# A change to a kernel

A Trainium2 kernel in raw Bass. Each change is traced through the code before it is run; then its result is given, and at the end why.

## The inputs

From the reference program:

~~~python
kernel_name = 'mk_seq_postln_d2_jaxref_r8_0048f4'
~~~

The reference program's inputs, by name, type and shape:

~~~text
L0_attn_x: float32 [2, 1024, 128]
L0_attn_w_q: float32 [128, 1024]
L0_attn_w_kv: float32 [128, 2048]
L0_attn_w_out: float32 [1024, 128]
L0_attn_b_out: float32 [128]
L0_attn_scale: float32 [1, 16, 1, 1]
L0_ffn_gate_w: float32 [8, 128]
L0_ffn_wg: float32 [8, 512, 128]
L0_ffn_wu: float32 [8, 512, 128]
L0_ffn_wd: float32 [8, 128, 512]
L1_attn_a_log: float32 [128, 16]
L1_attn_b: float32 [128, 16]
L1_attn_c: float32 [128, 16]
L1_attn_dt_w: float32 [128, 128]
L1_attn_dt_b: float32 [128]
L1_attn_conv_w: float32 [128, 1, 3]
L1_attn_conv_b: float32 [128]
L1_ffn_router_w: float32 [8, 128]
L1_ffn_w_fc: float32 [8, 512, 128]
L1_ffn_w_proj: float32 [8, 128, 512]
L1_ffn_shared_fc: float32 [512, 128]
L1_ffn_shared_proj: float32 [128, 512]
~~~

## The kernel

This version passes the check below. Parts that the changes do not touch are left out, as marked.

~~~python
import concourse.bass as bass
from concourse import mybir
from contextlib import ExitStack
F32 = mybir.dt.float32
F16 = mybir.dt.float16
BF16 = mybir.dt.bfloat16
U32 = mybir.dt.uint32
ALU = mybir.AluOpType
ACT = mybir.ActivationFunctionType
AX = mybir.AxisListType.X
P = 128
B, S, D = 2, 1024, 128
T = B * S
NT = T // P
H, DH = 16, 64
QKV = 3 * DH
E = 8
FF = 512
NC = FF // P
DS = 16
EPS = 1e-5
def high(ap):
    return ap.bitcast(BF16)
def wait(eng, sem, count):
    if not isinstance(count, int) or count > 0:
        eng.wait_ge(sem, count)
SLOTS = 16
QW = 256
KT = 4
PB = 5
LAG = 3
PJ = 8
VW = 130
STK = 5 * DH
WCH = 4
TB = NT // B
TILES = 23
NORM_I, PLACE_I = 5, 6
EARLY_ROWS_AT = 7
EARLY_TURN_AT = (16, 17)
EARLY_LOGITS_AT = (18, 19, 20)
CONSTANTS_I = 2
CONSTANTS_AT = (2, 3, 9, 11, 12, 14, 18)
SCATTER_AT = ((11, 12, 14, 18, 19, 25, 27, 28, 30), (2, 3, 9, 11, 12, 14, 18))
TAIL = 32
RESIDUAL_AT = 14
POOL_LO = (1, 15)
GROUP_AT = (0, 3, 5, 7)
SUM_AT = (1, 4, 6, 8)
VALUE_AT = (2, 4, 6, 10)
VALUE_LOW_AT = (5, 8, 13, 15)
NORM_AT = (4, 6, 8, 10)
TURN_AT = (6, 7, 9, 10, 11, 12, 13, 14)
OUT_TURN_AT = (24, 25, 31, 32, 35, 36, 37, 40)
OUT_AT = (41, 44, 47, 50, 57, 59, 61, 63)
UP_HIGH_AT = (18, 26)
UP_LOW_AT = (20, 28)
def low_count(n, pool):
    mine = [k for k in range(SLOTS) if (k in POOL_LO) == pool]
    return n // SLOTS * len(mine) + sum(k <= n % SLOTS for k in mine)
def proj_slot(j):
    return GROUP_AT[j // 2] + j % 2
def tp_slot(j):
    return TURN_AT[j]
def at_slot(place, s, n=PJ):
    return next((j for j in range(n) if place(j) == s), None)
def before(place, s, n=PJ):
    return sum(place(j) < s for j in range(n))
def turn_slot(u):
    return OUT_TURN_AT[u]
def out_slot(u):
    return OUT_AT[u]
def out_unit(s, place):
    for back in (0, 1):
        if (u := at_slot(place, s + 2 * SLOTS * back)) is not None:
            return back, u
    return None
def out_before(s, place):
    return before(place, s) + before(place, s + 2 * SLOTS) - PJ
CHUNK = 6
CHUNKS = 4
def chunk_tiles(c):
    return slice(CHUNK * c, min(CHUNK * c + CHUNK, TILES))
def sorted_rows(t):
    return t["w_or_rows"][:, 0:TILES * 2 * D].rearrange("p (j c) -> p j c", j=TILES)
def load_offsets(nc, t, ph, chunks=range(CHUNKS)):
    for c in chunks:
        _, values = nc.values_load_multi_w_load_instructions(
            t["at_w"][0:1, ph % 2, chunk_tiles(c)], engines=[mybir.EngineType.PE], min_val=0, max_val=(E - 1) * P,
            skip_runtime_bounds_check_because="the number of an expert was clamped to E - 1 before")
        for i, value in enumerate(values):
            t["weight_at"][ph, CHUNK * c + i] = value
class Semaphores:
    def __init__(self, nc, tag):
        self.nc, self.tag, self.made = nc, tag, []
    def __call__(self, name):
        self.made.append(self.nc.alloc_semaphore(name=f"{name}_{self.tag}"))
        return self.made[-1]
    def end(self):
        self.nc.clear_and_free_semaphores(self.made)
        self.nc.all_engine_barrier()
class Constants:
    def __init__(self, nc, t, io, sb, sem):
        self.t, self.io = t, io
        self.al, self.ab, self.na, self.en, self.ln, self.mxa, self.bb, self.cc = (
            sb("c_" + n, [P, DS], F32) for n in ("al", "ab", "na", "en", "ln", "mxa", "bb", "cc"))
        self.int_iota = sb("int_iota", [P, TILES], mybir.dt.int32)
        self.s_loaded, self.s_down, self.s_zero, self.s_cleared, self.s_made, self.s_sum, self.s_exp = (
            sem(n) for n in ("c_loaded", "c_down", "c_zero", "c_cleared", "c_made", "c_sum", "c_exp"))
# ... lines 110 to 125 left out
    def clear(self, eng):
        eng.memset(self.t["zero"][:, :], 0.0).then_inc(self.s_zero, 1)
# ... lines 128 to 146 left out
    def vector(self, eng):
        t, s_sum = self.t, self.s_sum
        eng.wait_ge(self.s_loaded, 16 * 9)
        eng.tensor_scalar(self.na[:, :], self.al[:, :], -1.0, None, ALU.mult).then_inc(s_sum, 1)
        eng.scalar_tensor_tensor(out=t["bc"][:, :], in0=self.bb[:, :], scalar=DT_RANGE / 2, in1=self.cc[:, :], op0=ALU.mult,
                                 op1=ALU.mult).then_inc(s_sum, 1)
        eng.tensor_scalar(self.mxa[:, :], self.al[:, :], 0.0, None, ALU.max).then_inc(s_sum, 1)
        eng.wait_ge(s_sum, 3)
        eng.tensor_tensor(self.ab[:, :], self.al[:, :], self.na[:, :], ALU.min).then_inc(s_sum, 1)
    def vector_ended(self, eng):
        t, s_sum = self.t, self.s_sum
        eng.wait_ge(self.s_exp, 2)
        eng.tensor_tensor(self.na[:, :], self.mxa[:, :], self.ln[:, :], ALU.add).then_inc(s_sum, 1)
        eng.wait_ge(s_sum, 5)
        eng.tensor_scalar(t["A_step"][:, :], self.na[:, :], -DT_RANGE / 2, None, ALU.mult).then_inc(s_sum, 1)
        eng.tensor_scalar(t["A_least"][:, :], self.na[:, :], -DT_MIN - DT_RANGE / 2, None, ALU.mult).then_inc(s_sum, 1)
        eng.tensor_scalar(t["dtb_half"][:, :], t["dtb"][:, :], 0.5, None, ALU.mult).then_inc(s_sum, 1)
    def scalar(self, eng):
        eng.wait_ge(self.s_sum, 4)
        eng.activation(self.en[:, :], self.ab[:, :], ACT.Exp).then_inc(self.s_exp, 1)
        eng.wait_ge(self.s_exp, 1)
        eng.activation(self.ln[:, :], self.en[:, :], ACT.Ln, bias=1.0).then_inc(self.s_exp, 1)
def attention(nc, io, t):
    es = ExitStack()
    sem = Semaphores(nc, "at")
    def sb(name, shape, dt):
        return es.enter_context(nc.sbuf_tensor(name, shape, dt))
    def ps(name, shape, dt):
        return es.enter_context(nc.psum_tensor(name, shape, dt))
    with es:
# ... lines 177 to 184 left out
        raw = sb("raw", [P, 4, 4, QKV], F32)
        sq = sb("sq", [P, 2, 4, 2, DH], F32)
        ss = sb("ss", [P, 2, 4, 2], F32)
        rn = sb("rn", [P, 2, 4, 2], F32)
        nrm = sb("nrm", [P, 2, 4, 2, DH], F32)
        stk = sb("stk", [P, 4, 4, STK], F16)
        QK = sb("QK", [P, 2, 3, T], F16)
        V = sb("V", [P, 2, NT, VW], F16)
        Pr = sb("Pr", [P, PB, KT, QW], F32)
        Pl = sb("Pl", [P, PB, KT, QW], F16)
        rden = sb("rden", [P, 4, 2], F32)
        Ob = sb("Ob", [P, NT, 2 * DH], F32)
        OT = sb("OT", [P, PJ, 2, P], F32)
        half = t["half"]
        bout = sb("bout", [P, D], F32)
        w_f32 = QK[:, 1, :, :].rearrange("p k t -> p (k t)").bitcast(F32)
        xT_f32 = Pr[:, 0:2, :, :].rearrange("p a b c -> p (a b c)")
        ss2 = sb("ss2", [P, 2, 4, 2], F32)
        wst = sb("wst", [P, 2 * FF], F32)
        SC = [ps(f"SC{i}", [P, KT, QW], F32) for i in range(2)]
        OP = [ps(f"OP{i}", [P, 512], F32) for i in range(2)]
# ... lines 206 to 231 left out
        s_v_low = sem("s_v_low")
        s_qk_high = sem("s_qk_high")
        s_k_copied = sem("s_k_copied")
        s_qk_low = sem("s_qk_low")
# ... lines 236 to 265 left out
        tiles, cum, base = (sb(n, [P, E], F32) for n in ("tiles0", "cum0", "base0"))
# ... lines 267 to 283 left out
        def heads(eng, emit, constants=None):
            for s in range(2 * SLOTS):
                emit(0, s)
            for i in range(1, H // 2):
                for s in range(2 * SLOTS):
                    emit(i, s)
            for s in range(TAIL):
                emit(H // 2, s)
                if s == SLOTS // 2 and constants:
                    constants(eng)
        def token_tile(h, v):
            return TB * (h // TB) + v % TB
        def head_of(h, v):
            return 2 * (h % TB) + v // TB
        def projection_bank(h, j):
            return OP[0] if isinstance(h, int) and h == 0 and j % 2 else M0
        def chunk(c):
            return slice(c * H * QKV // WCH, (c + 1) * H * QKV // WCH)
        def out_bank(i, u):
            return SC[0][:, 0, :] if isinstance(i, int) and i == H // 2 - 1 and u % 2 else M0[:, 0:2 * P]
        def ended(i):
            return isinstance(i, int) and i == H // 2
        def prepares(i, s):
            return not (isinstance(i, int) and 2 * i + s // SLOTS >= H - 1)
        def started(i, back):
            return not (isinstance(i, int) and i - back < 0)
        def exists(i, back):
            return started(i, back) and not (ended(i) and not back)
        @block.sync
        def _(eng):
            for c in range(WCH):
                eng.dma_start(w_f32[:, chunk(c)], io["wqkv"][:, chunk(c)]).then_inc(s_w_loaded[c], 16)
                if c == 0:
                    for m in range(2):
                        cs = slice(S * m, S * m + S)
                        eng.dma_start(xT_f32[:, cs], io["xT"][:, cs]).then_inc(s_x_loaded[m], 16)
                    eng.dma_start(scl[:, :], io["scale"].partition_broadcast(P)).then_inc(s_loaded["scl"], 16)
# ... lines 321 to 324 left out
            def load(i):
                wait(eng, s_up_low, 2 * i)
                eng.dma_start(wst[:, :], io["up0"][:, bass.ds(2 * FF * i, 2 * FF)]).then_inc(s_up_loaded, 16)
# ... lines 328 to 337 left out
        def _(eng):
            ident16, ident32 = t["ident16"], t["ident32"]
            def m0_free(h, j, i, s, here=0):
                wait(eng, s_squares, 8 * h + j)
                wait(eng, s_out_added, 8 * i + out_before(s + here, out_slot))
            def m1_free(h, j, i, s, here=0):
                wait(eng, s_turned_read_vector, 4 if h else (j + 1) // 2)
                wait(eng, s_turned_read_scalar, 8 * h - 4 + j if h else j // 2)
                wait(eng, s_out_turned_read, 8 * i + out_before(s + here, turn_slot))
            def proj(h, j):
                for r in range(2):
                    tile, hd = token_tile(h, 2 * j + r), head_of(h, 2 * j + r)
                    out = projection_bank(h, j)[:, QKV * r:QKV * r + QKV]
                    hi, lo = xT_hi[:, P * tile:P * tile + P], xT_lo[:, P * tile:P * tile + P]
                    wh, wl = w_hi[:, QKV * hd:QKV * hd + QKV], w_lo[:, QKV * hd:QKV * hd + QKV]
                    eng.matmul(out, hi, wh, start=True, stop=False)
                    eng.matmul(out, hi, wl, start=False, stop=False)
                    mm = eng.matmul(out, lo, wh, start=False, stop=True)
                mm.then_inc(s_projected, 1)
            def transposes(h, j):
                g = j // 2
                wait(eng, s_qk_high, 4 * h + g + 1)
                wait(eng, s_k_copied, 4 * h + g + 1)
                wait(eng, s_qk_low, 4 * h + g + 1)
                m1 = M1[:, :].bitcast(F16)
                for kind in range(3):
                    at = (0, 2 * DH, 3 * DH)[kind]
                    for r in range(2):
                        mm = eng.transpose(m1[:, (2 * kind + r) * P:(2 * kind + r + 1) * P],
                                           stk[:, g, 2 * (j % 2) + r, at:at + P], ident16[:, :])
                mm.then_inc(s_turned, 1)
            def scores(i, s):
                n, h, b = 32 * i + s, 2 * i + s // SLOTS, s // SLOTS
                s %= SLOTS
                bat, q, kh = s // 8, s % 8 // 2, s % 2
                if s == 0:
                    wait(eng, s_turned_read_vector, 4)
                    wait(eng, s_turned_read_scalar, 8 * h + 4)
                wait(eng, s_exps, n - 1)
                for kt in range(KT):
                    key = bat * S + (kh * KT + kt) * P
                    rhs = QK[:, b, 0, bat * S + q * QW:bat * S + q * QW + QW]
                    out = SC[s % 2][:, kt, :]
                    eng.matmul(out, QK[:, b, 1, key:key + P], rhs, start=True, stop=False)
                    mm = eng.matmul(out, QK[:, b, 2, key:key + P], rhs, start=False, stop=True)
                mm.then_inc(s_scores, 1)
            def av(i, s):
                n, h, b = 32 * i + s, 2 * i + s // SLOTS, s // SLOTS
                s %= SLOTS
                bat, kh, u = s // 8, s % 2, s // 2
                pool = s in POOL_LO
                wait(eng, s_low_probs_pool if pool else s_low_probs, low_count(n, pool))
                if s == 0:
                    wait(eng, s_v_high, 4 * h + 4)
                    wait(eng, s_v_low, 4 * h + 4)
                if kh == 0:
                    wait(eng, s_outputs, 16 * i + 8 * b + u - 1)
                for kt in range(KT):
                    tile = bat * 8 + kh * KT + kt
                    for r in range(2):
                        hi = high(Pr[:, n % PB, kt, P * r:P * r + P])[:, 1::2]
                        lo = Pl[:, n % PB, kt, P * r:P * r + P]
                        at = (DH + 1) * r
                        first = kh == 0 and kt == 0 and r == 0
                        last = kh == 1 and kt == KT - 1 and r == 1
                        eng.matmul(OP[u % 2][:, at:at + 65], hi, V[:, b, tile, 0:65],
                                   start=first, stop=False, skip_group_check=True)
                        eng.matmul(OP[u % 2][:, at:at + 64], hi, V[:, b, tile, 65:129],
                                   start=False, stop=False, skip_group_check=True)
                        mm = eng.matmul(OP[u % 2][:, at:at + 65], lo, V[:, b, tile, 0:65],
                                        start=False, stop=last, skip_group_check=True)
                mm.then_inc(s_av_products, 1)
            def out_transposes(i, u):
                wait(eng, s_outputs, 16 * i + 8 * (u // 4) + 4 + u % 4 + 1)
                for r in range(2):
                    mm = eng.transpose(M1[:, P * r:P * r + P], Ob[:, 2 * u + r, :], ident32[:, :])
                mm.then_inc(s_out_turned, 1)
            def out_product(i, u):
                wait(eng, s_out_turned_read, 8 * i + u + 1)
                for r in range(2):
                    pair = (2 * i + u // 4) % TB
                    mm = eng.matmul(out_bank(i, u)[:, P * r:P * r + P], OT[:, u, r, :],
                                    wo[:, D * pair:D * pair + D], start=True, stop=True)
                mm.then_inc(s_out_product, 1)
            def early(i, s):
# ... lines 423 to 432 left out
                if i == NORM_I and s in EARLY_LOGITS_AT:
# ... lines 434 to 438 left out
                    for k in range(3 * n, min(3 * n + 3, TB)):
                        mm = eng.matmul(M1[:, E * k:E * k + E], xT0[k // 4][:, P * (k % 4):P * (k % 4) + P], t["gate"][:, :], start=True,
                                        stop=True)
                    mm.then_inc(s_logits, 1)
                if (i, s) == (PLACE_I, 1):
# ... lines 444 to 446 left out
                    mask, n = t["mask"][:, 0, :], (TB + 1) * E
                    eng.matmul(M1[:, 0:n], t["tri16"][:, :], mask, start=True, stop=False, skip_group_check=True)
                    for k in range(1, TB + 1):
                        mm = eng.matmul(M1[:, E * k:n], t["ones16"][:, :], mask[:, 0:n - E * k], start=False,
                                        stop=k == TB, skip_group_check=True)
                    mm.then_inc(s_ranks, 1)
            def slot(i, s):
                h, sh = 2 * i + s // SLOTS, s % SLOTS
                pj, tp = before(proj_slot, sh), before(tp_slot, sh)
                if not prepares(i, s):
                    pj, tp = (0, 0) if ended(i) or s >= SLOTS else (pj, tp)
                nh = H if not prepares(i, s) else h + 1
                if isinstance(i, int) and i == 0 and s == SLOTS:
                    eng.wait_ge(s_w_low, WCH)
# ... lines 461 to 471 left out
                if (x := out_unit(s, out_slot)) and exists(i, x[0]):
                    if ended(i):
                        wait(eng, s_exps, 2 * SLOTS * (H // 2))
                        wait(eng, s_out_added, 8 * i + out_before(s, out_slot) - 1)
                    else:
                        m0_free(nh, pj, i, s)
                    out_product(i - x[0], x[1])
# ... lines 479 to 505 left out
        def _(eng):
            def read_proj(h, hb, j):
                J, G, g, b = 8 * h + j, 4 * h + j // 2, j // 2, j // 2 % 2
                r = 2 * (j % 2)
                wait(eng, s_projected, J + 1)
                if j % 2 == 0:
                    wait(eng, s_normalized, G - 3)
                    wait(eng, s_v_low, G - 3)
                    wait(eng, s_square_sums, G - 1)
                m0 = projection_bank(h, j)[:, 0:2 * QKV].rearrange("p (r c) -> p r c", r=2)
                eng.activation(raw[:, g, r:r + 2, :], m0, ACT.Copy).then_inc(s_raw_read, 1)
                eng.activation(sq[:, b, r:r + 2, :, :], m0[:, :, 0:2 * DH].rearrange("p r (k d) -> p r k d", k=2),
                               ACT.Square).then_inc(s_squares, 1)
            def high_values(h, hb, g):
                wait(eng, s_raw_read, 8 * h + 2 * g + 2)
                wait(eng, s_av_products, SLOTS * (h - 1))
                eng.activation(V[:, hb, 4 * g:4 * g + 4, 0:DH], raw[:, g, :, 2 * DH:QKV], ACT.Copy).then_inc(
                    s_v_high, 1)
            def read_transposes(h, hb, j):
                wait(eng, s_turned, 8 * h + j + 1)
                eng.activation(QK[:, hb, :, 2 * P * j:2 * P * j + 2 * P],
                               M1[:, :].bitcast(F16)[:, 0:6 * P].rearrange("p (k c) -> p k c", k=3),
                               ACT.Copy).then_inc(s_turned_read_scalar, 1)
            def read_out_transposes(i, u):
                wait(eng, s_out_turned, 8 * i + u + 1)
                eng.activation(OT[:, u, :, :], M1[:, 0:2 * P].rearrange("p (r c) -> p r c", r=2), ACT.Copy).then_inc(
                    s_out_turned_read, 1)
            def exps(i, s):
                n, hd = 32 * i + s, head_of(2 * i + s // SLOTS, s % SLOTS)
                if n == 0:
                    eng.wait_ge(s_head_scale, 1)
                wait(eng, s_scores, n + 1)
                wait(eng, s_av_products, n - PB + 1)
                eng.activation(Pr[:, n % PB, :, :], SC[s % 2][:, :, :], ACT.Exp,
                               bias=nesc[:, hd:hd + 1], scale=esc[:, hd:hd + 1]).then_inc(s_exps, 1)
            def early(i, s):
# ... lines 542 to 570 left out
            def high_up(i, c):
                wait(eng, s_up_loaded, 16 * i + 16)
                eng.activation(t["w0h"][i][:, FF * c:FF * c + FF], wst[:, FF * c:FF * c + FF],
                               ACT.Copy).then_inc(s_up_high, 1)
            def prepare(h, hb, s):
                if (j := at_slot(proj_slot, s)) is not None:
                    read_proj(h, hb, j)
                if (g := at_slot(VALUE_AT.__getitem__, s, 4)) is not None:
                    high_values(h, hb, g)
                if (j := at_slot(tp_slot, s)) is not None:
                    read_transposes(h, hb, j)
            for m in range(2):
                cs = slice(S * m, S * m + S)
                eng.wait_ge(s_x_loaded[m], 16)
                eng.activation(xT_hi[:, cs], xT_f32[:, cs], ACT.Copy).then_inc(s_x_high, 1)
# ... lines 586 to 600 left out
        def _(eng):
            def square_sums(h, hb, g):
                G, b = 4 * h + g, g % 2
                wait(eng, s_squares, 8 * h + 2 * g + 2)
                eng.tensor_reduce(ss[:, b, :, :], sq[:, b, :, :, :], AX, ALU.add).then_inc(s_square_sums, 1)
                wait(eng, s_square_sums, G + 1)
                wait(eng, s_inverse_norms, G - 1)
                eng.tensor_scalar(ss2[:, b, :, :], ss[:, b, :, :], 1e-24, None, ALU.max).then_inc(s_clamped, 1)
            def normalize(h, hb, g):
                G, b = 4 * h + g, g % 2
                wait(eng, s_inverse_norms, G + 1)
                wait(eng, s_raw_read, 8 * h + 2 * g + 2)
                wait(eng, s_qk_high, G - 1)
                wait(eng, s_qk_low, G - 1)
                qk = raw[:, g, :, 0:2 * DH].rearrange("p t (k d) -> p t k d", k=2)
                eng.tensor_tensor(nrm[:, b, :, :, :], qk, rn[:, b, :, :].unsqueeze(3).to_broadcast([P, 4, 2, DH]),
                                  ALU.mult).then_inc(s_normalized, 1)
            def high_parts(h, hb, g):
                G, b = 4 * h + g, g % 2
                wait(eng, s_normalized, G + 1)
                wait(eng, s_turned, 8 * (h - 1) + 2 * g + 2)
                out = stk[:, g, :, 0:4 * DH].rearrange("p t (k x) -> p t k x", k=2)[:, :, :, 0:DH]
                eng.tensor_copy(out, nrm[:, b, :, :, :]).then_inc(s_qk_high, 1)
            def copy_keys(h, hb, g):
                G, b = 4 * h + g, g % 2
                wait(eng, s_turned, 8 * (h - 1) + 2 * g + 2)
                eng.tensor_copy(stk[:, g, :, 4 * DH:5 * DH], nrm[:, b, :, 1, :]).then_inc(s_k_copied, 1)
            def read_transposes(h, hb, j):
                wait(eng, s_turned, 8 * h + j + 1)
                eng.tensor_copy(QK[:, hb, :, 2 * P * j:2 * P * j + 2 * P].bitcast(U32),
                                M1[:, 0:3 * P].bitcast(U32).rearrange("p (k c) -> p k c", k=3)).then_inc(
                                    s_turned_read_vector, 1)
            def low_probs(i, s):
                n = 32 * i + s
                wait(eng, s_exps, n + 1)
                wait(eng, s_av_products, n - PB + 1)
                pr = Pr[:, n % PB, :, :].rearrange("p a b -> p (a b)")
                eng.tensor_tensor(Pl[:, n % PB, :, :].rearrange("p a b -> p (a b)"), pr, high(pr)[:, 1::2],
                                  ALU.subtract).then_inc(s_low_probs, 1)
            def low_weights(c):
                eng.wait_ge(s_w_high, c + 1)
                eng.tensor_tensor(w_lo[:, chunk(c)], w_f32[:, chunk(c)], w_hi[:, chunk(c)],
                                  ALU.subtract).then_inc(s_w_low, 1)
            def start_residual():
                eng.wait_ge(s_loaded["x"], 32)
                eng.tensor_tensor(t["x"][:, :, :], t["x"][:, :, :],
                                  bout[:, :].unsqueeze(1).to_broadcast([P, NT, D]), ALU.add).then_inc(s_residual, 1)
            def read_out(i, s):
                b, u = s // SLOTS, s % SLOTS // 2
                m = 16 * i + 8 * b + u
                wait(eng, s_av_products, 2 * m + 2)
                wait(eng, s_outputs, m - 3)
                eng.reciprocal(rden[:, u % 4, :], OP[u % 2][:, DH:2 * DH + 2:DH + 1]).then_inc(s_inverse_sums, 1)
                wait(eng, s_inverse_sums, m + 1)
                o = OP[u % 2][:, 0:2 * DH + 2].rearrange("p (r c) -> p r c", r=2)
                rows, k = TB * b + 2 * (u % 4), u // 4
                eng.tensor_tensor(Ob[:, rows:rows + 2, DH * k:DH * k + DH], o[:, :, 0:DH],
                                  rden[:, u % 4, :].unsqueeze(2).to_broadcast([P, 2, DH]), ALU.mult).then_inc(
                                      s_outputs, 1)
            def add_out(i, u):
                wait(eng, s_out_product, 8 * i + u + 1)
                at = token_tile(2 * i + u // 4, 2 * (u % 4))
                acc = t["x"][:, at:at + 2, :]
                eng.tensor_tensor(acc, acc, out_bank(i, u).rearrange("p (r c) -> p r c", r=2),
                                  ALU.add).then_inc(s_out_added, 1)
            def head_scales():
                eng.tensor_scalar(nesc[:, :], esc[:, :], -1.0, None, ALU.mult).then_inc(s_head_scale, 1)
            def prepare(h, hb, s):
                if (g := at_slot(NORM_AT.__getitem__, s, 4)) is not None:
                    normalize(h, hb, g)
                    high_parts(h, hb, g)
                    copy_keys(h, hb, g)
                if (g := at_slot(SUM_AT.__getitem__, s, 4)) is not None:
                    square_sums(h, hb, g)
# ... lines 675 to 806 left out
            def low_up(i, c):
                wait(eng, s_up_high, 2 * i + c + 1)
                at = slice(FF * c, FF * c + FF)
                eng.tensor_tensor(t["w0l"][i][:, at], wst[:, at], t["w0h"][i][:, at],
                                  ALU.subtract).then_inc(s_up_low, 1)
            eng.memset(V[:, :, :, DH:DH + 1], 1.0).then_inc(s_ones, 1)
            eng.wait_ge(s_w_loaded[0], 16)
            eng.tensor_copy(w_hi[:, chunk(0)], w_f32[:, chunk(0)]).then_inc(s_w_high, 1)
            low_weights(0)
            for m in range(2):
                cs = slice(S * m, S * m + S)
                eng.wait_ge(s_x_high, m + 1)
                eng.tensor_tensor(xT_lo[:, cs], xT_f32[:, cs], xT_hi[:, cs], ALU.subtract).then_inc(s_x_low, 1)
# ... lines 820 to 835 left out
        def _(eng):
            def low_probs(i, s):
                n = 32 * i + s
                wait(eng, s_exps, n + 1)
                wait(eng, s_av_products, n - PB + 1)
                pr = Pr[:, n % PB, :, :].rearrange("p a b -> p (a b)")
                eng.tensor_tensor(Pl[:, n % PB, :, :].rearrange("p a b -> p (a b)"), pr, high(pr)[:, 1::2],
                                  ALU.subtract).then_inc(s_low_probs_pool, 1)
            def inverse_norms(h, hb, g):
                G, b = 4 * h + g, g % 2
                wait(eng, s_clamped, G + 1)
                wait(eng, s_normalized, G - 1)
                eng.tensor_tensor(rn[:, b, :, :], ss2[:, b, :, :],
                                  half[:, 0:1].unsqueeze(2).to_broadcast([P, 4, 2]), ALU.pow).then_inc(s_inverse_norms, 1)
            def low_values(h, hb, g):
                G, b = 4 * h + g, g % 2
                wait(eng, s_raw_read, 8 * h + 2 * g + 2)
                wait(eng, s_v_high, G + 1)
                v = V[:, hb, 4 * g:4 * g + 4, :]
                eng.tensor_tensor(v[:, :, DH + 1:2 * DH + 1], raw[:, g, :, 2 * DH:QKV], v[:, :, 0:DH],
                                  ALU.subtract).then_inc(s_v_low, 1)
            def low_parts(h, hb, g):
                G, b = 4 * h + g, g % 2
                wait(eng, s_qk_high, G + 1)
                both = stk[:, g, :, 0:4 * DH].rearrange("p t (k x) -> p t k x", k=2)
                eng.tensor_tensor(both[:, :, :, DH:2 * DH], nrm[:, b, :, :, :], both[:, :, :, 0:DH],
                                  ALU.subtract).then_inc(s_qk_low, 1)
            def prepare(h, hb, s):
                if (g := at_slot(VALUE_LOW_AT.__getitem__, s, 4)) is not None:
                    low_values(h, hb, g)
                if (g := at_slot(NORM_AT.__getitem__, s, 4)) is not None:
                    low_parts(h, hb, g)
                if (g := at_slot(SUM_AT.__getitem__, s, 4)) is not None:
                    inverse_norms(h, hb, g)
            def early(i, s):
                if i == CONSTANTS_I and s in CONSTANTS_AT:
                    constants.gpsimd(eng, CONSTANTS_AT.index(s))
                if (i, s) == (NORM_I, TB // 2 + 1):
                    eng.wait_ge(s_ve, 1)
                    eng.tensor_tensor(rstd[:, :], ve[:, :], half[:, 0:1].to_broadcast([P, TB]), ALU.pow).then_inc(
                        s_rstd, 1)
                if i in (PLACE_I, PLACE_I + 1) and s in SCATTER_AT[i - PLACE_I]:
                    m = (i - PLACE_I) * len(SCATTER_AT[0]) + SCATTER_AT[i - PLACE_I].index(s)
                    eng.wait_ge(s_exps, 2 * SLOTS * i + s)
                    if m == 0:
                        eng.wait_ge(s_slots, 1)
                        eng.wait_ge(s_split_low, 1)
# ... lines 883 to 887 left out
            def slot(i, s):
                h, sh = 2 * i + s // SLOTS, s % SLOTS
                if not ended(i) and sh in POOL_LO:
                    low_probs(i, s)
                if prepares(i, s):
                    prepare(h + 1, (s // SLOTS + 1) % 2, sh)
                early(i, s)
# ... lines 895 to 911 left out
SORTED = TILES * P
LAG2 = 2
HR = 3
YR = 8
NEA = 4
DT_MIN = 0.001
DT_RANGE = 0.1 - 0.001
# ... lines 919 to 922 left out
UNITS = SPARSE_3 + TILES
SORTED_FIRST = (0, TILES, SPARSE_2, SPARSE_3)
# ... lines 925 to 927 left out
LOW_AT = 20
TURN_1 = SHARED_0 - 2
STEP_1 = SHARED_0 + 3
AHEAD = 10
TURN_2 = SPARSE_2 + 5
def states_behind(u):
    n = AHEAD + 2 * (u - SPARSE_2)
    return range(n, n + 2) if AHEAD <= n < DS else ()
def sorted_tile(u):
    for phase, first in enumerate(SORTED_FIRST):
        if first <= u < first + TILES:
            return phase, u - first
    return None
def sorted_before(u):
    return sum(sorted_tile(v) is not None for v in range(u))
def shared_tile(u):
    for b, first in enumerate((SHARED_0, SHARED_1)):
        if first <= u < first + TB:
            return b, u - first
    return None
def shared_before(u):
    return sum(shared_tile(v) is not None for v in range(u))
NORMS = ((0, 1), (1, 0), (2, 0), (1, 1), (2, 1), (3, 0), (3, 1))
def norm_number(l, b):
    return NORMS.index((l, b))
ROUTES = (1, 2, 3)
def route_number(ph):
    return ROUTES.index(ph)
def mixtures(nc, io, t, out):
    es = ExitStack()
    sem = Semaphores(nc, "mx")
    with es:
        def sb(name, shape, dt):
            return es.enter_context(nc.sbuf_tensor(name, shape, dt))
# ... lines 962 to 992 left out
        tiles, cum, base = (sb(n, [P, E], F32) for n in ("tiles", "cum", "base"))
# ... lines 994 to 998 left out
        AB = [es.enter_context(nc.psum_tensor(f"AB{i}", [P, 512], F32)) for i in range(2)]
        UB = [es.enter_context(nc.psum_tensor(f"UB{i}", [P, 512], F32)) for i in range(2)]
        YB = [es.enter_context(nc.psum_tensor(f"YB{i}", [P, 512], F32)) for i in range(2)]
        DB = es.enter_context(nc.psum_tensor("DB", [P, 512], F32))
        XB = es.enter_context(nc.psum_tensor("XB", [P, 512], F32))
# ... lines 1004 to 1027 left out
        def turn_bank(l, b, h):
            return (UB if l == 2 else YB)[h]
        def route_bank(ph):
            return (None, YB[0], UB[0], UB[0])[ph]
        @block.sync
        def _(eng):
            def load(ph, c):
                J = TILES * ph
                js = chunk_tiles(c)
                eng.wait_ge(s_scattered[ph], 16 * 2 * TB)
                wait(eng, s_sorted_turned, J - TILES + js.stop)
                rows = xs[ph % 2].rearrange("(j p) c -> p j c", p=P)
                eng.dma_start(xg[:, js, :], rows[:, js, :]).then_inc(s_sorted_loaded[c], 16)
            def store(ph, j):
                J = TILES * ph + j
                eng.wait_ge(s_down_read, J + 1)
                eng.dma_start(ys[ph % 2][P * j:P * j + P, :], yb[:, J % YR, :]).then_inc(s_y_stored[J % YR], 16)
            def store_out(b):
                n = norm_number(3, b)
                rows = out[b].rearrange("(t p) d -> p t d", p=P)
                for h in range(2):
                    eng.wait_ge(s_rows, TB * n + 4 * h + 4)
                    at = TB * b + 4 * h
                    eng.dma_start(rows[:, 4 * h:4 * h + 4, :], x[:, at:at + 4, :]).then_inc(s_out, 16)
            def load_weights(c):
                cs = slice((E + 1) * P * c, (E + 1) * P * c + (E + 1) * P)
                eng.dma_start(stage[:, cs], io["up1"][:, cs]).then_inc(s_w1_loaded, 16)
                eng.dma_start(wd1[c][:, :], io["wd1"][:, cs]).then_inc(s_wd1_loaded, 16)
# ... lines 1056 to 1076 left out
        def _(eng):
# ... lines 1078 to 1095 left out
            def logits(ph):
                l, b = ph // 2, ph % 2
                eng.wait_ge(s_xT, 2 * norm_number(2 * l, b) + 2)
                for k in range(TB):
                    mm = eng.matmul(route_bank(ph)[:, E * k:E * k + E], xT[:, b * S + P * k:b * S + P * k + P],
                                    t[("gate", "router")[l]][:, :], start=True, stop=True)
                mm.then_inc(s_logits, 1)
            def ranks(ph):
                eng.wait_ge(s_mask, route_number(ph) + 1)
                b = ph % 2
                mask = t["mask"][:, b, :]
                at = route_bank(ph)[:, TB * E:TB * E + (TB + 1) * E]
                n = (TB + 1) * E
                eng.matmul(at, t["tri16"][:, :], mask, start=True, stop=False, skip_group_check=True)
                for k in range(1, TB + 1):
                    mm = eng.matmul(at[:, E * k:n], t["ones16"][:, :], mask[:, 0:n - E * k], start=False, stop=k == TB,
                                    skip_group_check=True)
                mm.then_inc(s_ranks, 1)
            def sorted_turn(u):
                ph, j = sorted_tile(u)
                J = TILES * ph + j
                if ph and j % CHUNK == 0:
                    eng.wait_ge(s_sorted_loaded[j // CHUNK], 16 * ph)
                wait(eng, s_sorted_read, J)
                for m in range(2):
                    mm = eng.transpose(XB[:, :].bitcast(F16)[:, P * m:P * m + P], xg[:, j, D * m:D * m + D],
                                       t["ident16"][:, :])
                mm.then_inc(s_sorted_turned, 1)
            def offsets(ph, chunks=range(CHUNKS)):
                eng.wait_ge(s_weight_offsets, route_number(ph) + 1)
                load_offsets(nc, t, ph, chunks)
            def weight_at(u):
                return t["weight_at"][sorted_tile(u)]
            def up_products(u):
                if sorted_tile(u):
# ... lines 1131 to 1136 left out
                    xh, xlo = xgT[:, u % HR, 0, :], xgT[:, u % HR, 1, :]
                else:
                    b, k = shared_tile(u)
                    l, at = 1, slice(E * P, E * P + P)
                    eng.wait_ge(s_xl, 2 * b + 2)
                    cols = slice(S * b + P * k, S * b + P * k + P)
                    xh, xlo = high(xT[:, cols])[:, 1::2], xl[:, cols]
                if l == 0:
                    wait(eng, s_hidden, u - 1)
                else:
                    wait(eng, s_activated, u - 1)
                if u == SHARED_0:
                    eng.wait_ge(s_w1_low, 2 * NC)
                wh, wl = up[l]
                for c in range(NC):
                    o = AB[u % 2][:, P * c:P * c + P]
                    eng.matmul(o, wh[c][:, at], xh, start=True, stop=False)
                    eng.matmul(o, wh[c][:, at], xlo, start=False, stop=False)
                    mm = eng.matmul(o, wl[c][:, at], xh, start=False, stop=True)
                mm.then_inc(s_gate_products, 1)
                if l == 0:
                    for c in range(NC):
                        o = UB[u % 2][:, P * c:P * c + P]
                        eng.matmul(o, wh[NC + c][:, at], xh, start=True, stop=False)
                        eng.matmul(o, wh[NC + c][:, at], xlo, start=False, stop=False)
                        mm = eng.matmul(o, wl[NC + c][:, at], xh, start=False, stop=True)
                    mm.then_inc(s_up_products, 1)
            def down_products(u):
                if sorted_tile(u):
                    l, at = sorted_tile(u)[0] // 2, bass.ds(weight_at(u), P)
                else:
                    l, at = 1, slice(E * P, E * P + P)
                if l == 0:
                    if u + LAG2 >= 2 * TILES:
                        eng.wait_ge(s_hidden, u + 1)
                else:
                    wait(eng, s_squared, u + 1 - 2 * TILES)
                if u == SHARED_0:
# ... lines 1175 to 1182 left out
            def step_products(b):
                eng.wait_ge(s_convolved, 3 * b + 3)
                eng.wait_ge(s_xT, 2 * norm_number(1, b) + 2)
                for h in range(2):
                    eng.matmul(turn_bank(1, b, h)[:, :], t["dtw"][:, :], xf[:, 512 * h:512 * h + 512], start=True,
                               stop=True).then_inc(s_step_products, 1)
            def state_products(b, n):
                N = DS * b + n
                if n == 0:
                    eng.wait_ge(s_sigmoids, 2 * b + 2)
                    wait(eng, s_state_added, 2 * b)
                    eng.wait_ge(s_diag, DS)
                eng.wait_ge(s_states, N + 1)
                for k in range(TB):
                    mm = eng.matmul(YB[k // 4][:, P * (k % 4):P * (k % 4) + P], st[:, N % HR, P * k:P * k + P],
                                    diag[:, n, :], start=n == 0 and k % 4 == 0, stop=n == DS - 1 and k % 4 == 3,
                                    skip_group_check=True)
                mm.then_inc(s_state_products, 1)
            sorted_turn(0)
# ... lines 1202 to 1252 left out
        def _(eng):
            def rows(l, b, halves=range(2)):
                n = norm_number(l, b)
                for k in range(4 * halves[0], 4 * halves[-1] + 4):
                    eng.wait_ge(s_nmr, 2 * n + k // 4 + 1)
                    xk = x[:, TB * b + k, :]
                    eng.activation(xk, xk, ACT.Identity, bias=nmr[:, b, k:k + 1], scale=rstd[:, b, k:k + 1]).then_inc(
                        s_rows, 1)
            def read(l, b):
                n = norm_number(l, b)
                for h in range(2):
                    eng.wait_ge(s_turned, 2 * n + h + 1)
                    at = b * S + 512 * h
                    eng.activation(xT[:, at:at + 512], turn_bank(l, b, h)[:, :], ACT.Copy).then_inc(s_xT, 1)
            def split_high(ph):
                l, b = ph // 2, ph % 2
                eng.wait_ge(s_rows, TB * norm_number(2 * l, b) + TB)
                eng.activation(split[:, b, :, 0:D], x[:, TB * b:TB * b + TB, :], ACT.Copy).then_inc(s_split_high, 1)
            def weights(ph):
                b = ph % 2
                eng.wait_ge(s_differences, route_number(ph) + 1)
                eng.activation(ex[:, b, :], df[:, b, :], ACT.Exp).then_inc(s_exp, 1)
            def w1_high(m):
                n = (E + 1) * P // 2
                eng.wait_ge(s_w1_loaded, 16 * (m // 2 + 1))
                eng.activation(w1h[m // 2][:, n * (m % 2):n * (m % 2) + n], stage[:, n * m:n * m + n],
                               ACT.Copy).then_inc(s_w1_high, 1)
            def sorted_read(u):
                J = sorted_before(u)
                eng.wait_ge(s_sorted_turned, J + 1)
                wait(eng, s_gate_products, u - 2)
                wait(eng, s_up_products, min(u - 2, 2 * TILES))
                eng.activation(xgT[:, u % HR, :, :].rearrange("p m s -> p (m s)"), XB[:, :].bitcast(F16)[:, 0:2 * P],
                               ACT.Copy).then_inc(s_sorted_read, 1)
            def activate(u):
                eng.wait_ge(s_gate_products, u + 1)
                if u < 2 * TILES:
                    wait(eng, s_hidden, u - 1)
                    eng.activation(act[:, u % 2, :], AB[u % 2][:, :], ACT.Silu).then_inc(s_activated, 1)
                    return
                eng.activation(act[:, u % 2, :], AB[u % 2][:, :], ACT.Relu).then_inc(s_activated, 1)
                eng.wait_ge(s_activated, u + 1)
                wait(eng, s_down_products, u - HR + 1)
                eng.activation(hid[:, u % HR, :], act[:, u % 2, :], ACT.Square).then_inc(s_squared, 1)
            def down_read(u):
                J = sorted_before(u)
                eng.wait_ge(s_down_products, u + 1)
                wait(eng, s_y_stored[J % YR], 16 * (J // YR))
                eng.activation(yb[:, J % YR, :], DB[:, 0:D], ACT.Copy).then_inc(s_down_read, 1)
            def sigmoids(b):
                wait(eng, s_decays, DS * b)
                for h in range(2):
                    eng.wait_ge(s_step_products, 2 * b + h + 1)
                    eng.activation(sg[:, 512 * h:512 * h + 512], turn_bank(1, b, h)[:, :], ACT.Tanh,
                                   bias=t["dtb_half"][:, 0:1], scale=0.5).then_inc(s_sigmoids, 1)
            def decays(b, n):
                N = DS * b + n
                eng.wait_ge(s_sigmoids, 2 * b + 2)
                wait(eng, s_states, N - NEA + 1)
                eng.activation(ea[:, N % NEA, :], sg, ACT.Exp, bias=t["A_least"][:, n:n + 1],
                               scale=t["A_step"][:, n:n + 1]).then_inc(s_decays, 1)
# ... lines 1314 to 1371 left out
        def _(eng):
# ... lines 1373 to 1388 left out
            def shifts(l, b, halves=range(2)):
                n = norm_number(l, b)
                for h in halves:
                    hs = slice(4 * h, 4 * h + 4)
                    eng.wait_ge(s_rstd, 2 * n + h + 1)
                    eng.scalar_tensor_tensor(out=nmr[:, b, hs], in0=mv[:, b, hs, 0], scalar=-1.0, in1=rstd[:, b, hs],
                                             op0=ALU.mult, op1=ALU.mult).then_inc(s_nmr, 1)
            def split_low(ph):
                b = ph % 2
                eng.wait_ge(s_split_high, route_number(ph) + 1)
                eng.tensor_tensor(split[:, b, :, D:2 * D], x[:, TB * b:TB * b + TB, :], split[:, b, :, 0:D],
                                  ALU.subtract).then_inc(s_split_low, 1)
# ... lines 1401 to 1421 left out
            def probabilities(ph):
                b = ph % 2
                eng.wait_ge(s_exp, route_number(ph) + 1)
                eng.tensor_scalar(e1[:, b, :], ex[:, b, :], 1.0, None, ALU.add).then_inc(s_denominator, 1)
                eng.wait_ge(s_denominator, route_number(ph) + 1)
                eng.reciprocal(pk[:, b, 0, :], e1[:, b, :]).then_inc(s_first_weight, 1)
                eng.wait_ge(s_first_weight, route_number(ph) + 1)
                eng.tensor_tensor(pk[:, b, 1, :], ex[:, b, :], pk[:, b, 0, :], ALU.mult).then_inc(s_second_weight, 1)
# ... lines 1430 to 1463 left out
            def w1_low(m):
                n = (E + 1) * P // 2
                eng.wait_ge(s_w1_high, m + 1)
                half = slice(n * (m % 2), n * (m % 2) + n)
                eng.tensor_tensor(w1l[m // 2][:, half], stage[:, n * m:n * m + n], w1h[m // 2][:, half],
                                  ALU.subtract).then_inc(s_w1_low, 1)
            def diagonal(n):
                eng.tensor_scalar(diag[:, n, :], t["ident32"][:, :], t["bc"][:, n:n + 1], None, ALU.mult).then_inc(
                    s_diag, 1)
            def hidden(u):
                eng.wait_ge(s_activated, u + 1)
                eng.wait_ge(s_up_products, u + 1)
                wait(eng, s_down_products, u - HR + 1)
                eng.tensor_tensor(hid[:, u % HR, :], act[:, u % 2, :], UB[u % 2][:, :], ALU.mult).then_inc(s_hidden, 1)
            def add_shared(u):
                b, k = shared_tile(u)
                eng.wait_ge(s_down_products, u + 1)
                xk = x[:, TB * b + k, :]
                eng.tensor_tensor(xk, xk, DB[:, 0:D], ALU.add).then_inc(s_shared_added, 1)
            def combine(ph, h):
                b = ph % 2
                eng.wait_ge(s_gathered[ph][h], 16 * TB)
                if ph > 1:
                    eng.wait_ge(s_shared_added, TB * b + TB)
                for k in range(2):
                    for i in range(4 * h, 4 * h + 4):
                        if k:
                            eng.wait_ge(s_combined, 2 * TB * ph + TB * h + i % 4 + 1)
                        xi = x[:, TB * b + i, :]
                        eng.scalar_tensor_tensor(out=xi, in0=yg[:, k, i, :], scalar=pk[:, b, k, i:i + 1], in1=xi,
                                                 op0=ALU.mult, op1=ALU.add).then_inc(s_combined, 1)
            def finish(ph):
                for h in range(2):
                    combine(ph, h)
                    statistics(ph // 2 * 2 + 1, ph % 2, (h,))
            def add_states(b):
                wait(eng, s_state_products, DS * b + DS)
                for h in range(2):
                    at = TB * b + 4 * h
                    eng.tensor_tensor(x[:, at:at + 4, :], x[:, at:at + 4, :],
                                      YB[h][:, :].rearrange("p (r c) -> p r c", r=4), ALU.add).then_inc(
                                          s_state_added, 1)
            def low(b):
                for h in range(2):
                    eng.wait_ge(s_xT, 2 * norm_number(2, b) + h + 1)
                    at = slice(b * S + 512 * h, b * S + 512 * h + 512)
                    eng.tensor_tensor(xl[:, at], xT[:, at], high(xT[:, at])[:, 1::2], ALU.subtract).then_inc(s_xl, 1)
            def convolve(b):
                xs = xT[:, b * S:b * S + S]
                eng.wait_ge(s_xT, 2 * norm_number(1, b) + 2)
                eng.tensor_scalar(xf, xs, t["cvw"][:, 1:2], t["cvb"][:, 0:1], ALU.mult, ALU.add).then_inc(
                    s_convolved, 1)
                eng.wait_ge(s_convolved, 3 * b + 1)
                eng.scalar_tensor_tensor(out=xf[:, 1:S], in0=xs[:, 0:S - 1], scalar=t["cvw"][:, 0:1], in1=xf[:, 1:S],
                                         op0=ALU.mult, op1=ALU.add).then_inc(s_convolved, 1)
                eng.wait_ge(s_convolved, 3 * b + 2)
                eng.scalar_tensor_tensor(out=xf[:, 0:S - 1], in0=xs[:, 1:S], scalar=t["cvw"][:, 2:3],
                                         in1=xf[:, 0:S - 1], op0=ALU.mult, op1=ALU.add).then_inc(s_convolved, 1)
            def step_inputs(b):
                eng.wait_ge(s_sigmoids, 2 * b + 2)
                eng.wait_ge(s_convolved, 3 * b + 3)
                wait(eng, s_states, DS * b)
                eng.scalar_tensor_tensor(out=us, in0=sg, scalar=1.0 + 2.0 * DT_MIN / DT_RANGE, in1=xf, op0=ALU.add,
                                         op1=ALU.mult).then_inc(s_step_inputs, 1)
            def scan(b, n):
                N = DS * b + n
                eng.wait_ge(s_step_inputs, b + 1)
                eng.wait_ge(s_decays, N + 1)
                wait(eng, s_state_products, N - HR + 1)
                eng.tensor_tensor_scan(st[:, N % HR, :], ea[:, N % NEA, :], us, 0.0, ALU.mult, ALU.add).then_inc(
                    s_states, 1)
# ... lines 1535 to 1599 left out
            def inverse_deviations(l, b):
                n = norm_number(l, b)
                for h in range(2):
                    hs = slice(4 * h, 4 * h + 4)
                    eng.wait_ge(s_ve, 2 * n + h + 1)
                    eng.tensor_tensor(rstd[:, b, hs], ve[:, b, hs], t["half"][:, 0:1].to_broadcast([P, 4]),
                                      ALU.pow).then_inc(s_rstd, 1)
            def scatter(ph, first=None):
                b = ph % 2
                eng.wait_ge(s_slots, route_number(ph) + 1)
                eng.wait_ge(s_split_low, route_number(ph) + 1)
                for k in range(2):
                    for i in range(TB):
                        if first is not None:
                            wait(eng, s_gate_products, first + TB * k + i)
                        eng.indirect_dma_start(
                            out=xs[b], out_offset=bass.IndirectOffsetOnAxis(ap=slots[:, b, k, i:i + 1], axis=0),
                            in_=split[:, b, i, :], in_offset=None).then_inc(s_scattered[ph], 16)
# ... lines 1618 to 1645 left out
def program(nc, io, out):
    ctx = ExitStack()
    with ctx:
        def sb(name, shape, dt):
            return ctx.enter_context(nc.sbuf_tensor(name, shape, dt))
        t = {
# ... lines 1652 to 1680 left out
            "xs": [nc.dram_tensor(f"xs{b}", (SORTED, 2 * D), F16).ap() for b in range(B)],
            "ys": [nc.dram_tensor(f"ys{b}", (SORTED, D), F32).ap() for b in range(B)],
# ... lines 1683 to 1691 left out
    def up(w):
        return w.reshape(-1, NC, P, D).transpose(3, 1, 0, 2).reshape(D, -1)
    def down(w):
        return w.reshape(-1, D, NC, P).transpose(3, 2, 0, 1).reshape(P, -1)
# ... lines 1696 to 1719 left out
def kernel(**inputs):
    import numpy as np
    import concourse.bacc as bacc
    from concourse.bass_utils import run_bass_kernel_spmd as run
    nc = bacc.Bacc("TRN2", target_bir_lowering=False, num_devices=1)
    arrays = {f"in_{k}": v for k, v in layout(inputs).items()}
    io = {k[3:]: nc.dram_tensor(k, a.shape, mybir.dt.from_np(a.dtype), kind="ExternalInput").ap()
          for k, a in arrays.items()}
    out = nc.dram_tensor("out", (B, S, D), F32, kind="ExternalOutput").ap()
    program(nc, io, out)
    return run(nc, [arrays], core_ids=[0]).results[0]["out"]
~~~

## The check

Each version is built for the chip and then run in the instruction-level simulator with its race detector on. The run must end, and the outputs must be finite and agree with the reference within bounds. A version can fail by a data race, a semaphore race, a deadlock, NaN or inf, wrong values, a read of memory that it has not written, or a refusal by the build. The simulator fills memory that was never written with NaN and refuses most reads of bytes that still belong to an earlier tile.

## Change 1, to the kernel above

~~~diff
--- before.py
+++ after.py
@@ -379,7 +379,7 @@
                     rhs = QK[:, b, 0, bat * S + q * QW:bat * S + q * QW + QW]
                     out = SC[s % 2][:, kt, :]
                     eng.matmul(out, QK[:, b, 1, key:key + P], rhs, start=True, stop=False)
-                    mm = eng.matmul(out, QK[:, b, 2, key:key + P], rhs, start=False, stop=True)
+                    mm = eng.matmul(out, QK[0:64, b, 2, key:key + P], rhs[0:64], start=False, stop=False); mm = eng.matmul(out, QK[64:128, b, 2, key:key + P], rhs[64:128], start=False, stop=True)
                 mm.then_inc(s_scores, 1)
             def av(i, s):
                 n, h, b = 32 * i + s, 2 * i + s // SLOTS, s // SLOTS
~~~

### Trace

1. The diff has one hunk, in `scores(i, s)` on the tensor queue.
   - The second matmul of each `kt`, over 128 contraction rows, becomes two: rows 0:64 with `stop=False`, then rows 64:128 with `stop=True`.
   - Operands are `QK[..., b, 2, key:key + P]` (F16) and `rhs`. The output is `SC[s % 2][:, kt, :]`, F32, 256 columns. `mm` now names the last half, and `s_scores` still gets one increment per slot.

2. Are the new operands legal and complete?
   - `rhs` is `QK[:, b, 0, ...]`, an access pattern of shape [128, 256], so `rhs[0:64]` and `rhs[64:128]` are [64, 256]. The stationary slices are [64, 128].
   - Both operands of a half start at the same partition, 0 or 64, which are permitted row positions. The output starts at partition 0 with 128 columns of the array, so the column position is 0.
   - Sizes stay under one bank: 256 × 4 = 1024 bytes. F16 matches F16. No legality fault shows.

3. Is the arithmetic the same? The old term sums over rows 0 to 127. The new terms sum over 0..63 and 64..127, each row once. The partial sums are added in fp32, so only rounding changes. In exact arithmetic the values hold.

4. Do the accumulation bits still work?
   - `SC[i]` has 4 × 1024 bytes = two banks, with `kt` 0,1 in the first and 2,3 in the second.
   - For `kt=0`, `start=True` clears the first bank's bits and sets columns 0..255; both halves then find the bits set and add.
   - For `kt=1`, `start=True` clears the whole bank's bits again, but `kt=0` has had its three products issued, and its data are not cleared.
   - `kt=2` and `kt=3` repeat this in the second bank. No group is left open when the next starts.

5. Are the semaphores intact?
   - First trip n=0: `wait(eng, s_exps, -1)` issues nothing, twelve matmuls go out instead of eight, and the last increments `s_scores` to 1; `exps` waits for n + 1 = 1.
   - Middle trip n=100: the wait is `s_exps` ≥ 99, which covers slot 98, the earlier user of `SC[0]`. The increment makes 101.
   - Last trip n=255: the wait is for 254, the increment gives 256. `wait(eng, s_exps, 2 * SLOTS * (H // 2))` asks for 256, which is reached.
   - The trainium-side order that makes one increment enough is that matmuls complete in program order, as the Trainium skill's TensorE page says. Counts close.

6. Are the readers and writers of `QK` still ordered? At `s == 0` the waits `s_turned_read_vector, 4` and `s_turned_read_scalar, 8 * h + 4` stand before the first matmul. The new pair reads exactly the bytes the old one read, with the same last instruction bearing the increment. The overwrite guard on `QK` is unchanged.

7. What orders the two new matmuls against each other at the PSUM port?
   - Take n=0, `kt=0`. The first matmul has K=128 and spans all four row groups. The next occupies rows 0..63, row tile 0. The third occupies rows 64..127, row tile 64. Both halves use the full column width and write `SC[0][:, 0, :]`: the same bank, the same four quadrants, the same 256 columns.
   - The two halves are adjacent on the queue. No wait and no full-array matmul lies between them; the line puts them side by side after a semicolon.
   - The Trainium skill's PSUM page states that different row tiles cannot access one PSUM bank at the same time and that software must synchronise them. It records two TensorE writes from different row tiles of one tiling mode into one bank × quadrant as raising the collision error at four or more fp32 columns per matmul. Here there are 256.
   - The TensorE page says matmuls in distinct row groups run concurrently, starting about 4 ns apart. In-order completion does not separate 256 columns of streaming. Queue order therefore does not close this suspicion.

8. How often is it met? It occurs four times per slot, from n=0, `kt=0`, through n=255. No branch avoids it. The neighbouring full-array matmuls of `kt` and `kt+1` use all row groups, so those pairs are not two disjoint row tiles.

9. Could another user of the bank matter? `out_bank` gives `SC[0][:, 0, :]` only for i = H // 2 - 1, and that product waits on `s_exps` reaching 256 in the ended part. That is unaffected. `early` is partly left out, but nothing in it sits between the two halves.

10. Weighing: operands, values, accumulation bits and semaphore counts close. The one open finding is the pair of concurrent row tiles writing one bank, present from the first score product on. The remaining doubt is whether the check models row-tile concurrency or treats the tensor queue as serial; if serial, the sums are right. The forecast is a PSUM bank conflict between the two half-contraction matmuls.

Verdict before the run: it fails with a data race (chance of passing: 35 in 100).

### Result

The version failed with a data race.

~~~text
PsumBankConflict: PSUM bank conflict (core 0): PE WRITE(SC0) and the earlier PE WRITE(SC0) both use PSUM bank 0, partitions 0-31, and nothing orders them: the earlier instruction is PE instruction #98 and engine PE is only synchronized with PE instructions through #96. PSUM collision: two Tensor Engine matmuls from different row tiles (stationary operands at SBUF partitions 0 and 64, tiling mode 64x128) write the same PSUM bank quadrant (partitions 0-127 and 0-127) without ordering. The PE array runs different row tiles of one tiling mode concurrently; on trn2 this is NRT error 1004 (PSUM_COLLISION) at 4 or more fp32 columns per matmul and silently wrong sums at 1-2 columns.
Prior Instruction I-259 :  PE Matmult out=[dt.float32@SC0_set:[[1024, 128], [1, 256]]] in=[dt.float16@QK_set:[[12288, 64], [1, 256]], dt.float16@QK_set+4096:[[12288, 64], [1, 128]]] start_tensor_calc=False stop_tensor_calc=False tile_size=(64, 128) tile_position=(0, 0) 
Current Instruction I-260 :  PE Matmult out=[dt.float32@SC0_set:[[1024, 128], [1, 256]]] in=[dt.float16@QK_set+786432:[[12288, 64], [1, 256]], dt.float16@QK_set+790528:[[12288, 64], [1, 128]]] start_tensor_calc=False stop_tensor_calc=True tile_size=(64, 128) tile_position=(64, 0) 
~~~

## Trying a fix

Step 7 found this fault: I-259 at tile_position (0, 0) and I-260 at (64, 0) both write SC0, bank 0, and PE is synchronized only through #96, not #98. One repair is a completion wait between the halves. Alternating their order keeps neighbouring `kt` on one row tile.

~~~diff
--- before.py
+++ after.py
@@ -234,4 +234,5 @@
         s_k_copied = sem("s_k_copied")
         s_qk_low = sem("s_qk_low")
+        s_score_half = sem("s_score_half")
         s_turned = sem("s_turned")
         s_outputs = sem("s_outputs")
@@ -380,5 +381,8 @@
                     out = SC[s % 2][:, kt, :]
                     eng.matmul(out, QK[:, b, 1, key:key + P], rhs, start=True, stop=False)
-                    mm = eng.matmul(out, QK[0:64, b, 2, key:key + P], rhs[0:64], start=False, stop=False); mm = eng.matmul(out, QK[64:128, b, 2, key:key + P], rhs[64:128], start=False, stop=True)
+                    one, two = (slice(0, 64), slice(64, 128)) if kt % 2 == 0 else (slice(64, 128), slice(0, 64))
+                    eng.matmul(out, QK[one, b, 2, key:key + P], rhs[one], start=False, stop=False).then_inc(s_score_half, 1)
+                    wait(eng, s_score_half, KT * n + kt + 1)
+                    mm = eng.matmul(out, QK[two, b, 2, key:key + P], rhs[two], start=False, stop=True)
                 mm.then_inc(s_scores, 1)
             def av(i, s):
~~~

Each second half now starts after its first half completed. Across `kt` 0 to 1 and 2 to 3 the adjacent halves share a row tile. The new count is 4n + kt + 1, from 1 at the first wait to 1024 at n=255, kt=3, with no increment left uncounted. Risks are one more semaphore, a ceiling on its value, and a full-array matmul beside a half being judged unordered; the message did not flag that last pair. Chance of passing: 86 in 100.

The patched version passed the check.

The patched version passed, which confirms that a completion wait between the halves together with their alternating order satisfies the check; it was not run on a chip. The patch cures the fault and keeps the split, but gives up the overlap of the two halves in all 1024 pairs. The waits were not run without the alternating order of the halves, so the need for that order is not proven. The highest awaited count, 1024, met no ceiling in this run.

## Why change 1 failed

The Trainium skill's PSUM page gives the rule: different row tiles must not access one PSUM bank at the same time, and software must order them. Before the change every score product spanned all 128 contraction rows, so `scores` held no two row tiles. A chip would be harmed: the same page measured error 1004 at four or more fp32 columns per matmul, and here there are 256.

The trace in hindsight. The forecast was right. Step 7 decided it and holds: it placed the halves in row tiles 0 and 64, on one bank and the same quadrants, and refused queue order as a cure.

Recounted: twelve matmuls per slot, a wait for 99 and a count of 101 at n=100, 254 and 256 at n=255, and four such pairs per slot. The patched version keeps these counts and adds one more count, which reaches 4 × 256 = 1024.

Step 10 left open whether the check models row-tile concurrency; the result settles that it does. Step 3's claim that only rounding changes had no output to support it in the failing run; the patched version, which keeps the split sum, agreed with the reference within bounds. Step 9 mentions the partly left-out `early`, but `scores` is printed whole, so nothing rested on it.

To carry over. When a matmul's contraction is split by partition, check which row tile each piece occupies and which PSUM bank and quadrants it writes. Pieces in different row tiles of one tiling mode that write the same bank and quadrant need real ordering, or a move to separate banks or quadrants or to one row tile, even within one accumulation.
